# A change to a kernel

A Trainium2 kernel in Tile. Each change is traced through the code before it is run; then its result is given, and at the end why.

## The reference

~~~python
import numpy as np
import jax
import jax.numpy as jnp
def _softmax(x, axis=-1):
    return jax.nn.softmax(x, axis=axis)
def _gelu(x):
    return jax.nn.gelu(x, approximate=True)
def _silu(x):
    return jax.nn.silu(x)
def _sigmoid(x):
    return jax.nn.sigmoid(x)
def _layernorm(x, axis=-1, eps=1e-05):
    m = jnp.mean(x, axis=axis, keepdims=True)
    v = jnp.var(x, axis=axis, keepdims=True)
    return (x - m) / jnp.sqrt(v + eps)
def _scatter_add(tgt, idx, src, axis=0):
    return tgt.at[idx].add(src)
def _segment_sum(src, seg, n):
    return jax.ops.segment_sum(src, seg, n)
kernel_name = 'mk_sandwich_d1_jaxref_r4_050e3d'
def setup_inputs(seed: int=0):
    np.random.seed(seed)
    _w = jnp.asarray
    def _L0_attn_setup():
        import jax, jax.numpy as jnp
        import numpy as np
        H = 1024
        D = H // 4
        key = jax.random.key(seed)
        k1, k2, k3, k4, k5 = jax.random.split(key, 5)
        x = jax.random.normal(k1, (4, 1024, H), dtype=jnp.float32)
        s_in = 1.0 / np.sqrt(H)
        Wqkv = jax.random.normal(k2, (H, 3 * D), dtype=jnp.float32) * s_in
        bqkv = jax.random.normal(k3, (3 * D,), dtype=jnp.float32) * 0.01
        Wo = jax.random.normal(k4, (D, H), dtype=jnp.float32) * (1.0 / np.sqrt(D))
        bo = jax.random.normal(k5, (H,), dtype=jnp.float32) * 0.01
        return {'x': x, 'Wqkv': Wqkv, 'bqkv': bqkv, 'Wo': Wo, 'bo': bo}
    _L0_attn_in = _L0_attn_setup()
    def _L0_ffn_setup():
        import jax, jax.numpy as jnp
        import numpy as np
        D = 1024
        F = 2752
        B, S = (4, 512)
        key = jax.random.key(seed)
        k_x, k_g, k_u, k_d = jax.random.split(key, 4)
        scale = 0.02
        return {'x': jax.random.normal(k_x, (B, S, D), dtype=jnp.float32), 'W_gate': jax.random.normal(k_g, (F, D), dtype=jnp.float32) * scale, 'W_up': jax.random.normal(k_u, (F, D), dtype=jnp.float32) * scale, 'W_down': jax.random.normal(k_d, (D, F), dtype=jnp.float32) * scale}
    _L0_ffn_in = _L0_ffn_setup()
    _d = {'L0_attn_x': _L0_attn_in['x'], 'L0_attn_Wqkv': _L0_attn_in['Wqkv'], 'L0_attn_bqkv': _L0_attn_in['bqkv'], 'L0_attn_Wo': _L0_attn_in['Wo'], 'L0_attn_bo': _L0_attn_in['bo'], 'L0_ffn_W_gate': _L0_ffn_in['W_gate'], 'L0_ffn_W_up': _L0_ffn_in['W_up'], 'L0_ffn_W_down': _L0_ffn_in['W_down']}
    _x0 = _d['L0_attn_x']
    _d['L0_attn_x'] = jax.random.normal(jax.random.fold_in(jax.random.key(seed), 1), (1, 2048, 1024), dtype=_x0.dtype)
    del _x0
    return _d
def reference(L0_attn_x, L0_attn_Wqkv, L0_attn_bqkv, L0_attn_Wo, L0_attn_bo, L0_ffn_W_gate, L0_ffn_W_up, L0_ffn_W_down):
    def _L0_attn_ref(x, Wqkv, bqkv, Wo, bo):
        import jax, jax.numpy as jnp
        import numpy as np
        H = 1024
        D = H // 4
        B, S, C = x.shape
        d = C // 4
        qkv = jnp.einsum('bsc,cf->bsf', x, Wqkv) + bqkv
        qkv = qkv.reshape(B, S, 3, d)
        q, k, v = (qkv[:, :, 0], qkv[:, :, 1], qkv[:, :, 2])
        scale = 1.0 / jnp.sqrt(jnp.float32(d)).astype(x.dtype)
        attn = jnp.einsum('bqd,bkd->bqk', q, k) * scale
        attn = jax.nn.softmax(attn, axis=-1)
        out = jnp.einsum('bqk,bkd->bqd', attn, v)
        return jnp.einsum('bqd,dc->bqc', out, Wo) + bo
    def _L0_ffn_ref(x, W_gate, W_up, W_down):
        import jax, jax.numpy as jnp
        import numpy as np
        D = 1024
        F = 2752
        B, S = (4, 512)
        out_shape = x.shape[:-1] + (W_down.shape[0],)
        xt = x.reshape(-1, x.shape[-1])
        up = xt @ W_up.T
        gate = jax.nn.silu(xt @ W_gate.T)
        y = gate * up @ W_down.T
        return y.reshape(out_shape)
    x = L0_attn_x
    x = x + _layernorm(_L0_attn_ref(_layernorm(x, axis=-1), L0_attn_Wqkv, L0_attn_bqkv, L0_attn_Wo, L0_attn_bo), axis=-1)
    x = x + _layernorm(_L0_ffn_ref(_layernorm(x, axis=-1), L0_ffn_W_gate, L0_ffn_W_up, L0_ffn_W_down), axis=-1)
    return x
_drawn_inputs = setup_inputs
def setup_inputs(seed=0):
    import zlib
    import numpy as np
    out = dict(_drawn_inputs(seed))
    spreads = {}
    factors = {}
    for name, (base, spread) in spreads.items():
        noise = np.random.default_rng([zlib.crc32(name.encode()), seed]).standard_normal(out[name].shape)
        drawn = base * np.exp(spread * noise) if base else spread * noise
        out[name] = jnp.asarray(drawn.astype(out[name].dtype))
    for name, factor in factors.items():
        out[name] = (out[name] * factor).astype(out[name].dtype)
    return out
~~~

## The kernel

This version passes the check below.

~~~python
from contextlib import ExitStack
import concourse.bass as bass
import concourse.tile as tile
from concourse import mybir
from concourse.masks import make_identity
from concourse._compat import with_exitstack
F32 = mybir.dt.float32
F32R = mybir.dt.float32r
AF = mybir.ActivationFunctionType
ALU = mybir.AluOpType
AX = mybir.AxisListType
PSUM = bass.MemoryType.PSUM
P = 128
T = 2048
C = 1024
D = 256
F = 2752
NT = T // P
NC_ = C // P
G = 512
NG = T // G
TB = G // P
FB = F // P
FR = F - FB * P
NKB = T // P
EPS = 1e-5
@with_exitstack
def block_kernel(ctx, tc, x, wqk, wv, bqk, bv, wo, bo, wgu, wlast, wd, out):
    nc = tc.nc
    def pool(name, side=None, **kw):
        return tc.alloc_tile_pool(name=name, bufs=1, side=side, reuse_waits="tile", **kw)
    def tl(p, shape, dt, name):
        return p.tile(shape, dt, tag=name, name=name, bufs=1)
    cpool = pool("const")
    ident = tl(cpool, [P, P], F32, "ident")
    make_identity(nc, ident)
    bqk_s = tl(cpool, [P, 4], F32, "bqk_s")
    bv_s = tl(cpool, [P, D], F32, "bv_s")
    bo_s = tl(cpool, [P, C], F32, "bo_s")
    mhalf = tl(cpool, [P, 1], F32, "mhalf")
    nc.vector.memset(mhalf, -0.5)
    ones = tl(cpool, [P, 2], F32, "ones")
    nc.vector.memset(ones, 1.0)
    NSM = 10
    small = [tl(cpool, [P, 32], F32, f"small{i}") for i in range(NSM)]
    small_n = [0]
    def small_tile():
        small_n[0] += 1
        return small[small_n[0] % NSM]
    bank_pool = pool("banks", space=PSUM)
    bank = [tl(bank_pool, [P, 512], F32, f"bank{i}") for i in range(8)]
    dram = ctx.enter_context(tc.tile_pool(name="dram", bufs=1, space=bass.MemoryType.DRAM))
    q_d = [tl(dram, [P, 2, G], F32, f"q_d{g}") for g in range(NG)]
    xn_d = [tl(dram, [P, C], F32, f"xn_d{t}") for t in range(TB)]
    at_d = [tl(dram, [P, C], F32, f"at_d{t}") for t in range(NT)]
    x1_d = [tl(dram, [P, C], F32, f"x1_d{t}") for t in range(NT)]
    a1 = tl(cpool, [P, 8, 2, 512], F32R, "a1")
    a2 = tl(cpool, [P, 8, 2, 512], F32R, "a2")
    f4 = [tl(cpool, [P, C], F32, f"f4_{i}") for i in range(5)]
    f2 = [tl(cpool, [P, 512], F32, f"f2_{i}") for i in range(5)]
    rpool = pool("right", side="right")
    kx = tl(rpool, [P, 8, 2, 512], F32R, "kx")
    wvo = tl(rpool, [P, 4, 2, 512], F32R, "wvo")
    qa = tl(rpool, [P, 2, 2, 512], F32R, "qa")
    def slot(t, i):
        return t[:, i, :, :]
    def f32(ap):
        return ap.bitcast(F32)
    def split(hi, lo, src, lo_engine=None):
        nc.scalar.copy(hi, src)
        (lo_engine or nc.vector).tensor_tensor(lo, src, f32(hi), ALU.subtract)
    def norm_stats(halves):
        s = small_tile()
        for i, h in enumerate(halves):
            nc.vector.bn_stats(s[:, 6 * i : 6 * i + 6], h)
        return norm_finish(s)
    def norm_finish(s):
        nc.vector.bn_aggr(s[:, 12:14], s[:, 0:12])
        nc.gpsimd.tensor_scalar(s[:, 14:15], s[:, 13:14], EPS, None, ALU.add)
        nc.gpsimd.tensor_tensor(s[:, 15:16], s[:, 14:15], mhalf, ALU.pow)
        return s[:, 12:13], s[:, 15:16], s
    def norm_rows(t):
        m, r, _ = norm_stats([t[:, 0:512], t[:, 512:1024]])
        nc.vector.tensor_scalar(t, t, m, r, ALU.subtract, ALU.mult)
    def transpose_rows(t, dst, tb, banks):
        for hf in range(2):
            b = banks[hf]
            for j in range(4):
                cb = 4 * hf + j
                nc.tensor.transpose(b[:, j * P : (j + 1) * P], t[:, cb * P : (cb + 1) * P], ident)
            src = b.rearrange("p (j t) -> p j t", j=4)
            cols = slice(tb * P, (tb + 1) * P)
            split(dst[:, 4 * hf : 4 * hf + 4, 0, cols], dst[:, 4 * hf : 4 * hf + 4, 1, cols], src)
    def mm3(o, w, m, first, last):
        nc.tensor.matmul(o, w[0], m[0], start=first, stop=False)
        nc.tensor.matmul(o, w[0], m[1], start=False, stop=False)
        nc.tensor.matmul(o, w[1], m[0], start=False, stop=last)
    def kT(d, g):
        return slot(kx, 4 * d + g)
    vt = a1.rearrange("p a b c -> p (a b c)").rearrange("p (k h d) -> p k h d", h=2, d=D)
    xin, wraw, qst = f4[0:3], f4[3:5], f2[0:2]
    vst = [f2[4][:, 0:D], f2[4][:, D:]]
    wv_s = wvo.rearrange("p a b c -> p (a b c)").rearrange("p (k h d) -> p k h d", h=2, d=D)
    wqk_pool = pool("wqk", side="right")
    wqk_s = [tl(wqk_pool, [P, 8, 2, P], F32R, f"wqk{i}") for i in range(4)]
    x0_pool = pool("x0")
    xT = [tl(x0_pool, [P, 8, 2, G], F32R, "xT0"), a2]
    def load_x(t):
        nc.sync.dma_start(xin[t % 3], x[t * P : (t + 1) * P, :])
    raw_n = [0]
    def load_wqk(i):
        r = wraw[raw_n[0] % 2].rearrange("p (c f) -> p c f", f=P)
        raw_n[0] += 1
        nc.scalar.dma_start(r, wqk[i])
        split(wqk_s[i][:, :, 0, :], wqk_s[i][:, :, 1, :], r)
    def load_wv(i):
        r = wraw[raw_n[0] % 2].rearrange("p (c f) -> p c f", f=D)
        raw_n[0] += 1
        nc.scalar.dma_start(r, wv[:, 4 * i : 4 * i + 4, :])
        split(wv_s[:, 4 * i : 4 * i + 4, 0, :], wv_s[:, 4 * i : 4 * i + 4, 1, :], r)
    def prep1(t, banks):
        norm_rows(xin[t % 3])
        transpose_rows(xin[t % 3], xT[(t // TB) % 2], t % TB, banks)
        if t + 3 < NT:
            load_x(t + 3)
    def qk(g, i, b):
        xg = xT[g % 2]
        for c in range(8):
            mm3(b, (wqk_s[i][:, c, 0, :], wqk_s[i][:, c, 1, :]), (xg[:, c, 0, :], xg[:, c, 1, :]), c == 0, c == 7)
        if i < 2 or g == 0:
            dst = kT(i, g) if i < 2 else qa[:, i - 2, :, :]
            nc.scalar.activation(dst[:, 0, :], b, AF.Identity, bias=bqk_s[:, i : i + 1])
            nc.vector.scalar_tensor_tensor(dst[:, 1, :], b, bqk_s[:, i : i + 1], f32(dst[:, 0, :]), ALU.add, ALU.subtract)
        else:
            s = qst[i % 2]
            nc.scalar.activation(s, b, AF.Identity, bias=bqk_s[:, i : i + 1])
            nc.sync.dma_start(q_d[g][:, i - 2, :], s)
    def v_block(g, tb, b):
        xg = xT[g % 2]
        cols = slice(tb * P, (tb + 1) * P)
        for c in range(8):
            nc.tensor.matmul(b, xg[:, c, 0, cols], wv_s[:, c, :, :].rearrange("p a f -> p (a f)"), start=(c == 0), stop=False)
            nc.tensor.matmul(b[:, D:], xg[:, c, 1, cols], wv_s[:, c, 0, :], start=False, stop=(c == 7))
        k = g * TB + tb
        s = vst[tb % 2]
        nc.vector.tensor_tensor(s, b[:, :D], bv_s, ALU.add)
        nc.vector.tensor_tensor(s, b[:, D:], s, ALU.add)
        split(vt[:, k, 0, :], vt[:, k, 1, :], s)
    load_x(0)
    load_wv(0)
    load_x(1)
    load_wv(1)
    load_x(2)
    nc.scalar.dma_start(bv_s, bv.partition_broadcast(P))
    nc.scalar.dma_start(bqk_s, bqk)
    for tb in range(TB):
        prep1(tb, (bank[2 * (tb % 2)], bank[2 * (tb % 2) + 1]))
        load_wqk(tb)
        v_block(0, tb, bank[6 + tb % 2])
    nc.scalar.dma_start(bo_s, bo.partition_broadcast(P))
    NS = 24
    NPS = 8
    LAG = 2
    qraw = f4[4].rearrange("p (d q) -> p d q", d=2)
    qs, st, ps = [qa, None], [None] * NS, [None] * NPS
    mx, acc = f2[0:2], f2[3:5]
    oT = a2[:, 0:2, :, :]
    xr, at = f4[0:2], f4[2:4]
    wo_s = wvo.rearrange("p a b c -> p (a b c)").rearrange("p (d h c) -> p d h c", d=2, h=2)
    def stile(g, kb):
        return st[(16 * g + kb + 8) % NS]
    def pslot(g, kb):
        return ps[(16 * g + kb) % NPS]
    def q_load(g):
        nc.sync.dma_start(qraw, q_d[g])
        q = qs[g % 2]
        nc.gpsimd.tensor_copy(q[:, :, 0, :], qraw)
        nc.gpsimd.tensor_tensor(q[:, :, 1, :], qraw, f32(q[:, :, 0, :]), ALU.subtract)
    def scores(g, kb):
        b = bank[kb % 4]
        q = qs[g % 2]
        cols = slice((kb % 4) * P, (kb % 4 + 1) * P)
        for d in range(2):
            k = kT(d, kb // 4)
            mm3(b, (k[:, 0, cols], k[:, 1, cols]), (q[:, d, 0, :], q[:, d, 1, :]), d == 0, d == 1)
        nc.scalar.copy(stile(g, kb), b)
        if kb == 1:
            nc.vector.tensor_tensor(mx[g % 2], b, stile(g, 0), ALU.max)
        elif kb > 1:
            nc.vector.tensor_tensor(mx[g % 2], b, mx[g % 2], ALU.max)
    def max_rows(g, b):
        for j in range(4):
            nc.tensor.transpose(b[:, j * P : (j + 1) * P], mx[g % 2][:, j * P : (j + 1) * P], ident)
        s = small_tile()
        nc.vector.tensor_reduce(s[:, 0:4], b.rearrange("p (j k) -> p j k", j=4), AX.X, ALU.max)
        nc.vector.tensor_copy(mx[g % 2].rearrange("p (j k) -> p j k", j=4), s[:, 0:4].unsqueeze(2).to_broadcast([P, 4, P]))
    def max_cols(g, b):
        for j in range(4):
            nc.tensor.transpose(b[:, j * P : (j + 1) * P], mx[g % 2][:, j * P : (j + 1) * P], ident)
        nc.scalar.copy(mx[g % 2], b)
    def shift_exp(n):
        g, kb = divmod(n, NKB)
        s = stile(g, kb)
        tc.keep_in_program_order(nc.vector.tensor_tensor(s, s, mx[g % 2], ALU.subtract))
        nc.scalar.activation(s, s, AF.Exp, scale=1.0 / 16.0)
    def split_p(n):
        g, kb = divmod(n, NKB)
        s, p = stile(g, kb), pslot(g, kb)
        split(p[:, 0, :], p[:, 1, :], s)
        if kb == 1:
            nc.gpsimd.tensor_tensor(acc[g % 2], s, stile(g, 0), ALU.add)
        elif kb > 1:
            nc.gpsimd.tensor_tensor(acc[g % 2], s, acc[g % 2], ALU.add)
    soft_n = [0, 0]
    def soft_step(limit):
        if soft_n[0] < min(limit + LAG, NG * NKB):
            shift_exp(soft_n[0])
            soft_n[0] += 1
        if soft_n[1] < limit and soft_n[1] <= soft_n[0] - LAG or soft_n[0] == NG * NKB and soft_n[1] < limit:
            split_p(soft_n[1])
            soft_n[1] += 1
    def attend(g, kb):
        p = pslot(g, kb)
        for d in range(2):
            cols = slice(d * P, (d + 1) * P)
            mm3(bank[4 + d], (vt[:, kb, 0, cols], vt[:, kb, 1, cols]), (p[:, 0, :], p[:, 1, :]), kb == 0, kb == NKB - 1)
    def attend_out():
        for d in range(2):
            split(oT[:, d, 0, :], oT[:, d, 1, :], bank[4 + d])
    def proj(g):
        b = bank[4]
        for tb in range(TB):
            nc.tensor.matmul(b[:, 2 * tb : 2 * tb + 2], acc[g % 2][:, tb * P : (tb + 1) * P], ones, start=True, stop=True)
        rs = small_tile()
        nc.vector.reciprocal(rs[:, 0:8], b[:, 0:8])
        for tb in range(TB):
            i = g * TB + tb
            a = at[tb % 2]
            for h in range(2):
                b = bank[((6, 0, 2, 6) if g < 2 else (6, 2, 6, 2))[tb] + h]
                cols = slice(h * 512, h * 512 + 512)
                tok = slice(tb * P, (tb + 1) * P)
                for d in range(2):
                    mm3(b, (oT[:, d, 0, tok], oT[:, d, 1, tok]), (wo_s[:, d, 0, cols], wo_s[:, d, 1, cols]), d == 0, d == 1)
                nc.vector.scalar_tensor_tensor(a[:, cols], b, rs[:, 2 * tb : 2 * tb + 1], bo_s[:, cols], ALU.mult, ALU.add)
            nc.sync.dma_start(at_d[i], a)
    def residual(t, a, xt):
        nc.sync.dma_start(a, at_d[t])
        nc.sync.dma_start(xt, x[t * P : (t + 1) * P, :])
        m, r, s = norm_stats([a[:, 0:512], a[:, 512:1024]])
        nc.gpsimd.tensor_scalar(s[:, 16:17], m, r, -1.0, ALU.mult, ALU.mult)
        nc.scalar.activation(a, a, AF.Identity, bias=s[:, 16:17], scale=r)
        nc.gpsimd.tensor_tensor(xt, xt, a, ALU.add)
        nc.sync.dma_start(x1_d[t], xt)
        m, r, s = norm_stats([xt[:, 0:512], xt[:, 512:1024]])
        nc.gpsimd.tensor_scalar(s[:, 16:17], m, r, -1.0, ALU.mult, ALU.mult)
        nc.scalar.activation(a, xt, AF.Identity, bias=s[:, 16:17], scale=r)
    for g in range(NG):
        for i in range(4):
            qk(g, i, bank[4 + i % 2])
            if g + 1 < NG:
                prep1((g + 1) * TB + i, (bank[2 * (i % 2)], bank[2 * (i % 2) + 1]))
        if 0 < g < NG - 1:
            for tb in range(TB):
                v_block(g, tb, bank[6 + tb % 2])
    x0_pool.release()
    wqk_pool.release()
    spool = pool("s")
    qp_pool = pool("qp", side="right")
    qb = tl(qp_pool, [P, 2, 2, 512], F32R, "qb")
    p01 = tl(qp_pool, [P, 2, 2, 512], F32R, "p01")
    xi = [tl(qp_pool, [P, C], F32, f"xi{i}") for i in range(4)]
    for i in range(NS):
        st[i] = xi[i // 2][:, (i % 2) * 512 : (i % 2) * 512 + 512] if i < 8 else tl(spool, [P, 512], F32, f"st{i}")
    qs[1] = qb
    for i in range(NPS):
        ps[i] = slot(p01, i) if i < 2 else slot(a2, i)
    for kb in range(NKB):
        scores(0, kb)
    q_load(1)
    for tb in range(TB):
        v_block(NG - 1, tb, bank[6 + tb % 2])
        if tb == 1:
            max_rows(0, bank[4])
        if tb == 3:
            max_cols(0, bank[5])
    for d in range(2):
        nc.scalar.dma_start(xr[d], wo[d * P : (d + 1) * P, :])
        split(wo_s[:, d, 0, :], wo_s[:, d, 1, :], xr[d])
    def as_wt(t):
        return t.rearrange("p a b c -> p (a b c)").rearrange("p (c h f) -> p c h f", h=2, f=P)
    wt = [as_wt(qb), as_wt(qa)]
    wr = [f4[4]]
    xT3 = kx
    gu = {}
    w_n, wd_n = [0], [0]
    def load_w(src):
        i = w_n[0]
        w_n[0] += 1
        r, w = wr[i % len(wr)].rearrange("p (c f) -> p c f", f=P), wt[i % len(wt)]
        nc.sync.dma_start(r, src)
        split(w[:, :, 0, :], w[:, :, 1, :], r)
        return w
    def gemm_gu(w, b):
        for c in range(8):
            mm3(b, (w[:, c, 0, :], w[:, c, 1, :]), (xT3[:, c, 0, :], xT3[:, c, 1, :]), c == 0, c == 7)
    for g in range(NG):
        if g + 1 < NG:
            for kb in range(NKB):
                scores(g + 1, kb)
                if kb >= 4:
                    soft_step(g * NKB + NPS)
            if g + 2 < NG:
                q_load(g + 2)
        if g > 0:
            proj(g - 1)
        for kb in range(NKB):
            attend(g, kb)
            if g + 1 < NG and kb == 3:
                max_rows(g + 1, bank[6])
            if g + 1 < NG and kb == 5:
                max_cols(g + 1, bank[7])
            soft_step(g * NKB + kb + 1 + NPS)
            if g == 1 and kb % 5 == 0:
                residual(kb // 5, xr[0], xr[1])
                nc.sync.dma_start(xn_d[kb // 5], xr[0])
            if g == NG - 2 and kb == 8:
                for tb in range(TB):
                    nc.sync.dma_start(xi[tb], xn_d[tb])
                gu[0] = (load_w(wgu[0, 0]), load_w(wgu[0, 1]))
            if g == NG - 2 and kb > 11:
                tb = kb - 12
                transpose_rows(xi[tb], kx, tb, (bank[2 * (tb % 2)], bank[2 * (tb % 2) + 1]))
        attend_out()
        if g == NG - 2:
            gemm_gu(gu[0][0], bank[0])
            gemm_gu(gu[0][1], bank[1])
    spool.release()
    spool = pool("p3")
    wt += [tl(spool, [P, 8, 2, P], F32R, f"wt{i}") for i in range(2)]
    wr += [tl(spool, [P, C], F32, "wr1")]
    ht20 = tl(spool, [P, 2, 512], F32R, "ht20")
    ht21 = tl(spool, [P, 2, 512], F32R, "ht21")
    wdt = [tl(spool, [P, 2, 512], F32R, "wdt0"), slot(p01, 0), slot(p01, 1)]
    wdr = f2[3:5]
    hs = f2[0:3]
    xo = xr
    y0 = [at[i // 2][:, (i % 2) * 512 : (i % 2) * 512 + 512] for i in range(4)]
    ht = [slot(a1, i) for i in range(8)] + [slot(a2, i) for i in range(8)] + [slot(wvo, i) for i in range(4)] + [ht20, ht21]
    def load_wd(fb, half, w=None):
        i = wd_n[0]
        wd_n[0] += 1
        r = wdr[i % 2]
        if w is None:
            w = wdt[i % 3]
        n = P if fb < FB else FR
        nc.sync.dma_start(r[:n, :], wd[fb * P : fb * P + n, half * 512 : half * 512 + 512])
        if fb < FB:
            split(w[:, 0, :], w[:, 1, :], r)
        else:
            split(w[0:FR, 0, :], w[FR : 2 * FR, 0, :], r[:FR, :])
        return w
    proj(NG - 1)
    nc.vector.memset(f32(ht[FB]), 0.0)
    h_n = [0]
    def gate_up(fb, mm, step, done=False):
        s = hs[h_n[0] % 3]
        h_n[0] += 1
        h = ht[fb]
        if fb < FB:
            bg, bu = mm[(2 * step) % 4], mm[(2 * step + 1) % 4]
            if not done:
                gemm_gu(gu[fb][0], bg)
                gemm_gu(gu[fb][1], bu)
            nc.scalar.activation(s, bg, AF.Silu)
            nc.vector.tensor_tensor(s, bu, s, ALU.mult)
            split(h[:, 0, :], h[:, 1, :], s)
        else:
            b = mm[(2 * step) % 4]
            gemm_gu(gu[fb][0], b)
            nc.scalar.activation(s[:FR, :], b[:FR, :], AF.Silu)
            nc.vector.tensor_tensor(s[:FR, :], b[FR : 2 * FR, :], s[:FR, :], ALU.mult)
            nc.scalar.copy(h[:FR, 0, :], s[:FR, :])
            nc.vector.tensor_copy(h[FR : 2 * FR, 0, :], s[:FR, :])
            nc.vector.tensor_tensor(h[:FR, 1, :], s[:FR, :], f32(h[:FR, 0, :]), ALU.subtract)
    def down(fb, w, acc):
        h = ht[fb]
        for tb in range(TB):
            cols = slice(tb * P, (tb + 1) * P)
            if fb < FB:
                mm3(acc[tb], (h[:, 0, cols], h[:, 1, cols]), (w[:, 0, :], w[:, 1, :]), fb == 0, False)
            else:
                nc.tensor.matmul(acc[tb], h[:, 0, cols], w[:, 0, :], start=False, stop=False)
                nc.tensor.matmul(acc[tb], h[:, 1, cols], w[:, 0, :], start=False, stop=True)
    for g in range(NG):
        mm = bank[0:4] if g % 2 == 0 else bank[4:8]
        acc = bank[4:8] if g % 2 == 0 else bank[0:4]
        for fb in range(FB + 1):
            if fb not in gu:
                gu[fb] = (load_w(wgu[fb, 0]), load_w(wgu[fb, 1])) if fb < FB else (load_w(wlast),)
            gate_up(fb, mm, fb, done=(g == 0 and fb == 0))
            if fb > 0:
                down(fb - 1, load_wd(fb - 1, 0), acc)
        gu = {}
        down(FB, load_wd(FB, 0), acc)
        for tb in range(TB):
            nc.vector.tensor_copy(y0[tb], acc[tb])
        for fb in range(FB + 1):
            down(fb, load_wd(fb, 1), mm)
            if g + 1 < NG and fb >= 4 and fb % 4 == 0 and fb // 4 <= TB:
                tb = fb // 4 - 1
                a = xi[2 * (tb % 2)]
                residual((g + 1) * TB + tb, a, xi[2 * (tb % 2) + 1])
                transpose_rows(a, xT3, tb, (acc[2 * (tb % 2)], acc[2 * (tb % 2) + 1]))
        if g + 1 < NG:
            gu[0] = (load_w(wgu[0, 0]), load_w(wgu[0, 1]))
        for tb in range(TB):
            t = g * TB + tb
            xt = xo[t % 2]
            nc.sync.dma_start(xt, x1_d[t])
            m, r, s = norm_stats([y0[tb], mm[tb]])
            nc.gpsimd.tensor_scalar(s[:, 16:17], m, r, -1.0, ALU.mult, ALU.mult)
            z = hs[h_n[0] % 3]
            h_n[0] += 1
            nc.scalar.activation(z, mm[tb], AF.Identity, bias=s[:, 16:17], scale=r)
            nc.vector.tensor_scalar(y0[tb], y0[tb], m, r, ALU.subtract, ALU.mult)
            nc.vector.tensor_tensor(xt[:, 512:], xt[:, 512:], z, ALU.add)
            nc.gpsimd.tensor_tensor(xt[:, :512], xt[:, :512], y0[tb], ALU.add)
            nc.sync.dma_start(out[t * P : (t + 1) * P, :], xt)
    spool.release()
    qp_pool.release()
    rpool.release()
    bank_pool.release()
    cpool.release()
def kernel(L0_attn_x, L0_attn_Wqkv, L0_attn_bqkv, L0_attn_Wo, L0_attn_bo, L0_ffn_W_gate, L0_ffn_W_up, L0_ffn_W_down):
    import numpy as np
    import concourse.bacc as bacc
    from concourse.bass_utils import run_bass_kernel_spmd
    def blocks(w):
        return w.reshape(NC_, P, -1, P).transpose(2, 1, 0, 3)
    x, w, b = np.asarray(L0_attn_x), np.asarray(L0_attn_Wqkv), np.asarray(L0_attn_bqkv)
    wgt, wut = np.asarray(L0_ffn_W_gate).T, np.asarray(L0_ffn_W_up).T
    arrays = {
        "x": x.reshape(T, C),
        "wqk": blocks(np.concatenate([w[:, D : 2 * D], w[:, :D]], axis=1)),
        "wv": w[:, 2 * D :].reshape(NC_, P, D).transpose(1, 0, 2),
        "bqk": np.concatenate([b[D : 2 * D], b[:D]]).reshape(4, P).T,
        "bv": b[2 * D :],
        "wo": np.asarray(L0_attn_Wo),
        "bo": np.asarray(L0_attn_bo),
        "wgu": np.stack([blocks(wgt[:, : FB * P]), blocks(wut[:, : FB * P])], axis=1),
        "wlast": blocks(np.concatenate([wgt[:, FB * P :], wut[:, FB * P :]], axis=1))[0],
        "wd": np.asarray(L0_ffn_W_down).T,
    }
    arrays = {n: np.ascontiguousarray(a) for n, a in arrays.items()}
    nc = bacc.Bacc("TRN2", target_bir_lowering=False, num_devices=1, dynamic_dma_scratch_size=2048)
    args = [nc.dram_tensor(n, a.shape, mybir.dt.from_np(a.dtype), kind="ExternalInput").ap() for n, a in arrays.items()]
    out = nc.dram_tensor("out", (T, C), F32, kind="ExternalOutput").ap()
    with tile.TileContext(nc) as tc:
        block_kernel(tc, *args, out)
    r = run_bass_kernel_spmd(nc, [arrays], core_ids=[0])
    return r.results[0]["out"].reshape(x.shape)
~~~

## The check

Each version is built for the chip and then run in the instruction-level simulator with its race detector on. The run must end, and the outputs must be finite and agree with the reference within bounds. A version can fail by a data race, a semaphore race, a deadlock, NaN or inf, wrong values, a read of memory that it has not written, or a refusal by the build. The simulator fills memory that was never written with NaN and refuses most reads of bytes that still belong to an earlier tile. Tile gives a tile its slot at its first write; tiles of one tag take their slots in the order in which the code first writes them, while other ready work may be reordered; a deadlock over slots is found when the kernel is built.

## Change 1, to the kernel above

~~~diff
--- before.py
+++ after.py
@@ -41,7 +41,8 @@
     nc.vector.memset(mhalf, -0.5)
     ones = tl(cpool, [P, 2], F32, "ones")
     nc.vector.memset(ones, 1.0)
-    NSM = 10
+    ys = [tl(cpool, [P, 32], F32, f"ys{i}") for i in range(4)]
+    NSM = 8
     small = [tl(cpool, [P, 32], F32, f"small{i}") for i in range(NSM)]
     small_n = [0]
     def small_tile():
@@ -347,12 +348,11 @@
     xo = xr
     y0 = [at[i // 2][:, (i % 2) * 512 : (i % 2) * 512 + 512] for i in range(4)]
     ht = [slot(a1, i) for i in range(8)] + [slot(a2, i) for i in range(8)] + [slot(wvo, i) for i in range(4)] + [ht20, ht21]
-    def load_wd(fb, half, w=None):
-        i = wd_n[0]
-        wd_n[0] += 1
-        r = wdr[i % 2]
+    def load_wd(fb, half, w=None, r=None):
         if w is None:
-            w = wdt[i % 3]
+            i = wd_n[0]
+            wd_n[0] += 1
+            r, w = wdr[i % 2], wdt[i % 3]
         n = P if fb < FB else FR
         nc.sync.dma_start(r[:n, :], wd[fb * P : fb * P + n, half * 512 : half * 512 + 512])
         if fb < FB:
@@ -383,15 +383,28 @@
             nc.scalar.copy(h[:FR, 0, :], s[:FR, :])
             nc.vector.tensor_copy(h[FR : 2 * FR, 0, :], s[:FR, :])
             nc.vector.tensor_tensor(h[:FR, 1, :], s[:FR, :], f32(h[:FR, 0, :]), ALU.subtract)
-    def down(fb, w, acc):
+    LATE = 8
+    def down(fb, w, acc, tbs=range(TB)):
         h = ht[fb]
-        for tb in range(TB):
+        for tb in tbs:
             cols = slice(tb * P, (tb + 1) * P)
             if fb < FB:
                 mm3(acc[tb], (h[:, 0, cols], h[:, 1, cols]), (w[:, 0, :], w[:, 1, :]), fb == 0, False)
             else:
                 nc.tensor.matmul(acc[tb], h[:, 0, cols], w[:, 0, :], start=False, stop=False)
                 nc.tensor.matmul(acc[tb], h[:, 1, cols], w[:, 0, :], start=False, stop=True)
+    def finish(t, s, y0, y1, xt):
+        nc.vector.bn_stats(s[:, 6:12], y1)
+        m, r, _ = norm_finish(s)
+        nc.vector.tensor_scalar(y0, y0, m, r, ALU.subtract, ALU.mult)
+        nc.vector.tensor_scalar(s[:, 16:17], m, r, -1.0, ALU.mult, ALU.mult)
+        z = hs[h_n[0] % 3]
+        h_n[0] += 1
+        nc.scalar.activation(z, y1, AF.Identity, bias=s[:, 16:17], scale=r)
+        nc.vector.tensor_tensor(xt[:, :512], xt[:, :512], y0, ALU.add)
+        nc.sync.dma_start(out[t * P : (t + 1) * P, :512], xt[:, :512])
+        nc.vector.tensor_tensor(xt[:, 512:], xt[:, 512:], z, ALU.add)
+        nc.scalar.dma_start(out[t * P : (t + 1) * P, 512:], xt[:, 512:])
     for g in range(NG):
         mm = bank[0:4] if g % 2 == 0 else bank[4:8]
         acc = bank[4:8] if g % 2 == 0 else bank[0:4]
@@ -405,28 +418,36 @@
         down(FB, load_wd(FB, 0), acc)
         for tb in range(TB):
             nc.vector.tensor_copy(y0[tb], acc[tb])
-        for fb in range(FB + 1):
+            nc.vector.bn_stats(ys[tb][:, 0:6], y0[tb])
+        last = g == NG - 1
+        if last:
+            for tb in range(TB):
+                nc.sync.dma_start(xi[tb], x1_d[g * TB + tb])
+        late = {}
+        for fb in range(FB + 1 - LATE if last else FB + 1):
             down(fb, load_wd(fb, 1), mm)
-            if g + 1 < NG and fb >= 4 and fb % 4 == 0 and fb // 4 <= TB:
+            if last and len(late) < LATE:
+                i = len(late)
+                r = wr[i // 2 % 2][:, (i % 2) * 512 : (i % 2) * 512 + 512]
+                late[FB + 1 - LATE + i] = load_wd(FB + 1 - LATE + i, 1, slot(kx, i), r)
+            if g + 1 < NG and fb % 4 == 1 and fb // 4 < TB:
+                tb = fb // 4
+                residual((g + 1) * TB + tb, xi[2 * (tb % 2)], xi[2 * (tb % 2) + 1])
+            if g + 1 < NG and fb % 4 == 0 and 0 < fb // 4 <= TB:
                 tb = fb // 4 - 1
-                a = xi[2 * (tb % 2)]
-                residual((g + 1) * TB + tb, a, xi[2 * (tb % 2) + 1])
-                transpose_rows(a, xT3, tb, (acc[2 * (tb % 2)], acc[2 * (tb % 2) + 1]))
+                transpose_rows(xi[2 * (tb % 2)], xT3, tb, (acc[2 * (tb % 2)], acc[2 * (tb % 2) + 1]))
         if g + 1 < NG:
             gu[0] = (load_w(wgu[0, 0]), load_w(wgu[0, 1]))
         for tb in range(TB):
             t = g * TB + tb
-            xt = xo[t % 2]
-            nc.sync.dma_start(xt, x1_d[t])
-            m, r, s = norm_stats([y0[tb], mm[tb]])
-            nc.gpsimd.tensor_scalar(s[:, 16:17], m, r, -1.0, ALU.mult, ALU.mult)
-            z = hs[h_n[0] % 3]
-            h_n[0] += 1
-            nc.scalar.activation(z, mm[tb], AF.Identity, bias=s[:, 16:17], scale=r)
-            nc.vector.tensor_scalar(y0[tb], y0[tb], m, r, ALU.subtract, ALU.mult)
-            nc.vector.tensor_tensor(xt[:, 512:], xt[:, 512:], z, ALU.add)
-            nc.gpsimd.tensor_tensor(xt[:, :512], xt[:, :512], y0[tb], ALU.add)
-            nc.sync.dma_start(out[t * P : (t + 1) * P, :], xt)
+            if last:
+                for fb in range(FB + 1 - LATE, FB + 1):
+                    down(fb, late[fb], mm, [tb])
+                xt = xi[tb]
+            else:
+                xt = xo[tb % 2]
+                nc.sync.dma_start(xt, x1_d[t])
+            finish(t, ys[tb], y0[tb], mm[tb], xt)
     spool.release()
     qp_pool.release()
     rpool.release()
@@ -456,7 +477,7 @@
     nc = bacc.Bacc("TRN2", target_bir_lowering=False, num_devices=1, dynamic_dma_scratch_size=2048)
     args = [nc.dram_tensor(n, a.shape, mybir.dt.from_np(a.dtype), kind="ExternalInput").ap() for n, a in arrays.items()]
     out = nc.dram_tensor("out", (T, C), F32, kind="ExternalOutput").ap()
-    with tile.TileContext(nc) as tc:
+    with tile.TileContext(nc, schedule_with_timeline_sim=True) as tc:
         block_kernel(tc, *args, out)
     r = run_bass_kernel_spmd(nc, [arrays], core_ids=[0])
     return r.results[0]["out"].reshape(x.shape)
~~~

### Trace

1. Hunks in order.
- `ys`: four new [128,32] fp32 tiles in `cpool`; `NSM` 10 to 8.
- `load_wd`: takes `r`; `wd_n` advances only when `w is None`.
- `down`: takes `tbs`; `LATE = 8`; new `finish` uses `s`, `hs`, `y0`, PSUM `y1`, two half-row stores to `out`.
- Main loop: `bn_stats` into `ys[tb][:, 0:6]`; last group loads `xi[tb]` from `x1_d`, preloads eight `wd` blocks into `slot(kx, i)` through `wr`; `residual` moves to `fb % 4 == 1`, `transpose_rows` stays at `fb % 4 == 0`.
- Tail: late `down` per `tb`, then `finish`.
- `TileContext` gains `schedule_with_timeline_sim=True`.

2. Space. Small tiles go from 10 to 8 + 4 = 12, each 32 × 4 = 128 bytes per partition: growth 256 bytes. Does that matter? Per-partition totals in KiB, phase 1: `ident` 0.5, `bv_s` 1, `bo_s` 4, `a1` 32, `a2` 32, `f4` 20, `f2` 10 = 99.5; `kx` 32, `wvo` 16, `qa` 8 = 56; `wqk_s` 4 × 8 = 32; `xT0` 32. Sum 219.5. Attention phase: 155.5 + `qb` 8 + `p01` 8 + `xi` 16 + 16 `st` tiles × 2 = 32, again 219.5. In bytes: 224768 + 12 × 128 = 226304, plus `bqk_s` 16, `mhalf` 4, `ones` 8 = 226332, plus the scratch of 2048 from `dynamic_dma_scratch_size=2048` = 228380. The Trainium skill, SBUF — State Buffer, gives 224 KiB active per partition, 229376 bytes. With the three tiny tiles padded to 128 bytes each the sum is 228736; 640 bytes remain. It fits, narrowly; any further reservation is not in the printed lines. Phase 3: 155.5 + 32 + `wt` 16 + `wr1` 4 + `ht20`, `ht21`, `wdt0` 12 = 219.5, the same total.

3. `NSM = 8`. Can a small tile be handed out again while live? Each `small_tile()` result is consumed inside the function that took it: `norm_rows`, `max_rows`, `proj` (`rs` is read over four `tb` with no `small_tile()` call between), and `residual` (two tiles in turn). Eight or even two would give the same program-order values; Tile orders the rewrite after the reads.

4. `ys`. Who writes before the first read? `nc.vector.bn_stats(ys[tb][:, 0:6], y0[tb])` follows the copy from `acc[tb]`; `finish` writes `s[:, 6:12]` from `y1`; `norm_finish` reads `0:12`, writes `12:14`, `14:15`, `15:16`; then `16:17` is written before the activation reads it. Every column read is written first, in each of the four groups. The order of halves (`y0`, then `mm[tb]`) matches the removed `norm_stats([y0[tb], mm[tb]])`. `y0[tb]` is untouched between its stats and `finish`: it lives in `at` = `f4[2:4]`, `proj` ended before the loop, and the loop's `residual` uses `xi`.

5. `finish` operands. `bn_stats` reads PSUM from VectorE, one PSUM input. `nc.vector.tensor_scalar(s[:, 16:17], m, r, -1.0, ...)`: input `m` and pointer `r` are both fp32, partitions 0..127, second scalar an immediate: −m·r. The activation gives `y1·r − m·r`. `y0` becomes (y0 − m)·r. Both halves add to `xt`. The two stores name disjoint columns `:512` and `512:` of `out`, from SP and ACT queues, no cast. The VectorE `bn_stats` and ScalarE read of `mm[tb]` share a bank, and the activation depends on `r`, which derives from that `bn_stats`; the order holds by data.

6. Moved `residual`, g < 3, fb 0..21 (F = 2752, FB = 21, FR = 64). `fb % 4 == 1`: fb 1, 5, 9, 13 give tb 0..3; fb 17 and 21 give 4 and 5, excluded by `fb // 4 < TB`. Transposes: fb 4, 8, 12, 16 give tb 0..3; fb 20 gives 5 > 4, excluded. Sequence: residual 0 writes `xi[0]` (fb 1), transpose 0 reads it (fb 4), residual 1 writes `xi[2]` (5), transpose 1 (8), residual 2 rewrites `xi[0]` (9), transpose 2 (12), residual 3 `xi[2]` (13), transpose 3 (16). Each read precedes the next rewrite. `x1_d[(g+1)*4+tb]` is written here and read in the next group. For g = 0, `x1_d[0..3]` come from `g == 1 and kb % 5 == 0`: kb 0, 5, 10, 15. Transposes write `acc` banks after the `y0` copies in program order, unchanged.

7. Last group, `xi[tb]` loads. `x1_d[12..15]` were stored during g = 2. `xi[0..3]` were last used by residual and transposes in g = 2; no residual runs at g = 3 because `g + 1 < NG` is false. Four distinct tiles hold four rows until `finish`, so nothing overwrites them.

8. Late loads. `range(FB + 1 - LATE)` = fb 0..13. For fb 0..7, i = 0..7 and keys are 14..21, which equals `range(14, 22)` in the tail. Is `kx` free? `xT3 = kx` is last read by `gemm_gu` in `gate_up(FB)` of g = 3, earlier in program order; no later transposes or `gemm_gu` occur. `slot(kx, i)` is [128, 2, 512] float32r, the shape of `wdt`. `r`: `i // 2 % 2` parses as `(i // 2) % 2`: i 0,1 use `wr[0]` halves, 2,3 `wr[1]`, 4,5 `wr[0]`, 6,7 `wr[1]`; each is [128, 512] fp32, and `wr` has two entries after `wr +=`. `load_w` is finished for g = 3, the last call being `wlast`. Each DMA into a half follows the earlier `split` reading it, an edge Tile draws from the access history. `wr[0]` = `f4[4]` overlaps neither `at` nor `xo` = `f4[0:2]`.

9. Ragged block, fb = 21 into slot 7. `split(w[0:FR, 0, :], w[FR : 2 * FR, 0, :], r[:FR, :])` writes hi on partitions 0..63 and lo on 64..127 of `w[:, 0, :]`; inputs `r[:64]` and `w[0:64]` both start at partition 0. `down` reads only `w[:, 0, :]`, all 128 partitions freshly written. `w[:, 1, :]` keeps stale `kx` data and is never read.

10. Accumulation. For g = 3, `mm = bank[4:8]`. fb 0 has `start=True` per bank; 1..13 accumulate; the tail adds 14..21 to `mm[tb]` alone, with stop on the last matmul of fb 21. The Trainium skill, PSUM — Partial Sum Buffer, states that a second group's first matmul in the same bank clears the bits. Is there one? Between fb 0 and the tail no matmul or transpose starts in banks 4..7; `finish` has no TensorE work. `finish(tb)` reads bank 4+tb while the tail writes bank 5+tb: different banks. `ht[14..21]` (`a2` slots 6, 7, `wvo`, `ht20`, `ht21`) are not rewritten after `gate_up`. All 22 blocks enter each sum once.

11. `wd_n` rotation. Normal loads still advance `i`; each `wdt[i % 3]` is consumed by the `down` in the same statement. Late loads skip the counter and use separate buffers. For g < 3, `xo[tb % 2]` equals `xo[t % 2]` since 4g is even.

12. `schedule_with_timeline_sim=True`. Its definition is not in the printed lines, and the Trainium skill does not say what it does. The dependencies above come from accesses in program order and `bn_stats`/`bn_aggr` pass state through `s` in SBUF.

13. Weighing. No unwritten read, no index slip and no broken accumulation group was found. The riskiest new access is the write of late weights into `slot(kx, i)`, closed by the position of `gate_up(fb, mm, fb, ...)` for g = 3 wholly before the second `for fb` loop and by `g + 1 < NG` guarding the transposes. Remaining exposure is the thin SBUF margin of step 2 and the unseen scheduler option, either of which would show as a build refusal. The forecast is a pass.

Verdict before the run: it passes the check (chance of passing: 82 in 100).

### Result

The version passed the check.

## Why change 1 passed

A near version gave wrong values:

~~~text
output 0 (1, 2048, 1024): relative error 2.047e-01 (under 2e-2 is asked for); farthest at (0, 678, 358): -0.24297654628753662 for 3.28843092918396
~~~

From that version to this one:

~~~diff
--- before.py
+++ after.py
@@ -42,5 +42,6 @@
     ones = tl(cpool, [P, 2], F32, "ones")
     nc.vector.memset(ones, 1.0)
-    NSM = 10
+    ys = [tl(cpool, [P, 32], F32, f"ys{i}") for i in range(4)]
+    NSM = 8
     small = [tl(cpool, [P, 32], F32, f"small{i}") for i in range(NSM)]
     small_n = [0]
@@ -348,10 +349,9 @@
     y0 = [at[i // 2][:, (i % 2) * 512 : (i % 2) * 512 + 512] for i in range(4)]
     ht = [slot(a1, i) for i in range(8)] + [slot(a2, i) for i in range(8)] + [slot(wvo, i) for i in range(4)] + [ht20, ht21]
-    def load_wd(fb, half, w=None):
-        i = wd_n[0]
-        wd_n[0] += 1
-        r = wdr[i % 2]
+    def load_wd(fb, half, w=None, r=None):
         if w is None:
-            w = wdt[i % 3]
+            i = wd_n[0]
+            wd_n[0] += 1
+            r, w = wdr[i % 2], wdt[i % 3]
         n = P if fb < FB else FR
         nc.sync.dma_start(r[:n, :], wd[fb * P : fb * P + n, half * 512 : half * 512 + 512])
@@ -417,5 +417,4 @@
         gu = {}
         down(FB, load_wd(FB, 0), acc)
-        ys = [small_tile() for tb in range(TB)]
         for tb in range(TB):
             nc.vector.tensor_copy(y0[tb], acc[tb])
@@ -429,5 +428,7 @@
             down(fb, load_wd(fb, 1), mm)
             if last and len(late) < LATE:
-                late[FB + 1 - LATE + len(late)] = load_wd(FB + 1 - LATE + len(late), 1, slot(kx, len(late)))
+                i = len(late)
+                r = wr[i // 2 % 2][:, (i % 2) * 512 : (i % 2) * 512 + 512]
+                late[FB + 1 - LATE + i] = load_wd(FB + 1 - LATE + i, 1, slot(kx, i), r)
             if g + 1 < NG and fb % 4 == 1 and fb // 4 < TB:
                 tb = fb // 4
~~~

The fragile place is the lifetime of the first-half statistics. `nc.vector.bn_stats(ys[tb][:, 0:6], y0[tb])` is written before the second `for fb` loop and read only in `finish`, after it. For g < 3 that loop calls `residual` four times, each taking two tiles through `small_tile()`: 8 calls.

The near version took `ys = [small_tile() for tb in range(TB)]` from the ring with `NSM = 10`. With `ys` at counts n+1..n+4, the residual calls take n+5..n+12, and n+11, n+12 equal n+1, n+2 modulo 10. The two `norm_stats` of the fourth `residual` therefore overwrote columns 0:6 of `ys[0]` and `ys[1]`. `finish` rewrites only `s[:, 6:12]`, so `bn_aggr` merged another tile's statistics: finite, wrong mean and scale. The rule comes from the code: the ring entries are fixed tiles, so the overwrite is an ordered write: no race and no unwritten read is reported, and only the comparison with the reference flags it.

The message agrees: row 678 = 5 × 128 + 38, so t = 5, g = 1, tb = 1, the block of `ys[1]`. The message names no tile, so the pairing is likely.

The passing version allocates `ys = [tl(cpool, [P, 32], F32, f"ys{i}") for i in range(4)]`, outside the ring. The original kernel was safe because `norm_stats([y0[tb], mm[tb]])` wrote and used its tile at once. Neither version was run on a chip here.

The trace in hindsight. The forecast was right. Steps 1, 3 and 4 decided it: `ys` as four tiles of their own, ring tiles consumed inside the function that took them, every `ys` column written before its read. Step 4 checked `y0[tb]` across the second loop but did not state that `ys[tb][:, 0:6]` must survive the 8 `small_tile()` calls there, and step 13 ranked `slot(kx, i)` as riskiest instead. Step 2 guessed the 128-byte padding of the tiny tiles; step 12 rested on the unprinted `schedule_with_timeline_sim=True`. The pass settles both for the build: the space fits and the option is accepted.

To carry over. When a change moves the write of a statistic earlier than its read, count the calls that advance a rotating scratch list such as `small_tile()` after the one that took the tile and up to the read, and compare with the list's length. Where the entries are fixed tiles that Tile orders, as here, a wrap that rewrites the value's columns is an ordered write and shows as wrong values, not as a race.
